# A change to a kernel

A Trainium2 kernel in raw Bass. Each change is traced through the code before it is run; then its result is given, and at the end why.

## The inputs

From the reference program:

~~~python
kernel_name = 'mk_macaron_d2_jaxref_r8_bc55f7'
~~~

The reference program's inputs, by name, type and shape:

~~~text
L0_attn_x: float32 [8, 512, 128]
L0_attn_Wq: float32 [1024, 128]
L0_attn_Wk: float32 [1024, 128]
L0_attn_Wv: float32 [1024, 128]
L0_attn_Wo: float32 [128, 1024]
L0_attn_bo: float32 [128]
L0_ffn_w_gate: float32 [352, 128]
L0_ffn_w_up: float32 [352, 128]
L0_ffn_w_down: float32 [128, 352]
L1_attn_w_qkv: float32 [6, 128, 384]
L1_attn_w_out: float32 [6, 128, 128]
L1_attn_b_out: float32 [6, 128]
L1_attn_gamma: float32 [6, 128]
L1_attn_beta: float32 [6, 128]
L1_ffn_Wg: float32 [8, 128]
L1_ffn_W1: float32 [8, 256, 128]
L1_ffn_W2: float32 [8, 256, 128]
L1_ffn_W3: float32 [8, 128, 256]
~~~

## The kernel

This version passes the check below. Parts that the changes do not touch are left out, as marked.

~~~python
from contextlib import ExitStack
import concourse.bass as bass
from concourse import mybir
F32 = mybir.dt.float32
I32 = mybir.dt.int32
F16 = mybir.dt.float16
BF16 = mybir.dt.bfloat16
ALU = mybir.AluOpType
ACT = mybir.ActivationFunctionType
AX = mybir.AxisListType
ds = bass.ds
P = 128
NB = 8
TPB = 4
SEQ = TPB * P
NT = NB * TPB
HEADS, DH = 16, 64
# ... lines 18 to 21 left out
BLK = 16
E = 8
# ... lines 24 to 26 left out
NTILES = 2 * NT + 8
DUMP = NTILES * P
ROW = 144
LN_EPS = 1e-5
SM_EPS = 1e-10
W_ATTN = 64.0
W_MOE = 256.0
EXP_MASK = 0x7F800000
RSQRT_SEED = float(0x5F3759DF)
ROUND_TO_HALF = 1.5 * 2.0 ** 22
FLOOR = 307.0 * 2.0 ** 14
CURVE = (0.185 * 2.0 ** 22) ** 0.5
class Chain:
    def __init__(self, eng, sem, base=0):
        self.eng, self.sem, self.base, self.n = eng, sem, base, 0
    def link(self, ins):
        self.n += 1
        ins.then_inc(self.sem, 1)
        self.eng.wait_ge(self.sem, self.base + self.n)
LN_LINKS = 15
FP4_LINKS = 8
def ln_stats(nc, ch, src, w, summed=False):
# ... lines 49 to 53 left out
    even, odd = w["stats"][:, 0:n, 0:3], w["stats"][:, 0:n, 3:6]
    var, y, s, mean, gap = (w[x][:, 0:n] for x in ("var", "rstd", "tmp", "mean", "gap"))
    v.tensor_tensor(mean, even[:, :, 1], odd[:, :, 1], ALU.add)
    v.tensor_tensor(gap, even[:, :, 1], odd[:, :, 1], ALU.subtract)
    ch.link(v.scalar_tensor_tensor(out=s, in0=even[:, :, 2], scalar=P * LN_EPS, in1=odd[:, :, 2], op0=ALU.add, op1=ALU.add))
    v.tensor_scalar(mean, mean, 0.5, None, ALU.mult)
    ch.link(v.scalar_tensor_tensor(out=gap, in0=gap, scalar=0.25, in1=gap, op0=ALU.mult, op1=ALU.mult))
    ch.link(v.scalar_tensor_tensor(out=var, in0=s, scalar=1.0 / P, in1=gap, op0=ALU.mult, op1=ALU.add))
# ... lines 62 to 64 left out
        ch.link(v.scalar_tensor_tensor(out=s, in0=s, scalar=-0.5, in1=var, op0=ALU.mult, op1=ALU.mult))
        ch.link(v.scalar_tensor_tensor(out=y, in0=s, scalar=1.5, in1=y, op0=ALU.add, op1=ALU.mult))
def ln_rstd_on_pool(nc, ch, w):
    p = nc.gpsimd
    even, odd = w["stats"][:, :, 0:3], w["stats"][:, :, 3:6]
    var, y, s, mean, gap = (w[x][:] for x in ("var", "rstd", "tmp", "mean", "gap"))
# ... lines 71 to 83 left out
        last = p.tensor_tensor(y, y, s, ALU.mult)
        ch.link(last)
def ln_apply(nc, src, dst, w, first=0):
    for t in range(src.shape[1]):
        c = slice(first + t, first + t + 1)
        last = nc.vector.tensor_scalar(dst[:, t, :], src[:, t, :], w["mean"][:, c], w["rstd"][:, c], ALU.subtract, ALU.mult)
# ... lines 90 to 93 left out
def fp4_grid(nc, ch, src, q, scale, w):
    n = src.shape[1]
    nb = n // BLK
    amax, rs = w["amax"][:, 0:nb], w["rscale"][:, 0:nb]
# ... lines 98 to 100 left out
    ch.link(nc.vector.tensor_reduce(amax, blk(src), AX.X, ALU.max, apply_absolute_value=True))
# ... lines 102 to 114 left out
def fp4_ratios(nc, src, rs, ratio):
    n = src.shape[1]
    nb = n // BLK
    blk = lambda a: a.rearrange("p (b k) -> p b k", k=BLK)
    return nc.vector.tensor_tensor(blk(ratio[:, 0:n]), blk(src), rs[:, 0:nb].unsqueeze(2).to_broadcast([P, nb, BLK]), ALU.mult)
def fp4_round(nc, ch, ratio, square, q):
    ch.link(nc.vector.scalar_tensor_tensor(out=ratio, in0=square, scalar=FLOOR, in1=ratio, op0=ALU.add, op1=ALU.add))
    return nc.vector.scalar_tensor_tensor(out=q, in0=square, scalar=FLOOR, in1=ratio, op0=ALU.add, op1=ALU.subtract)
def fp4_rescale(nc, q, scale, dst):
    nb = q.shape[1] // BLK
    return nc.gpsimd.tensor_tensor(dst.rearrange("p (b k) -> p b k", k=BLK), q.rearrange("p (b k) -> p b k", k=BLK),
                                   scale.unsqueeze(2).to_broadcast([P, nb, BLK]), ALU.mult)
def ln_scratch(sb, tag, n=TPB):
    return {"stats": sb(f"{tag}_stats", [P, n, 6]), **{x: sb(f"{tag}_{x}", [P, n]) for x in ("mean", "gap", "var", "rstd", "tmp")}}
class Scope:
    def __init__(self, nc, ctx, tag):
        self.nc, self.ctx, self.tag, self.sems = nc, ctx, tag, []
    def sb(self, name, shape, dt=F32):
        return self.ctx.enter_context(self.nc.sbuf_tensor(f"{self.tag}_{name}", shape, dt))
# ... lines 134 to 136 left out
    def sem(self, name):
        self.sems.append(self.ctx.enter_context(self.nc.semaphore(f"{self.tag}_{name}")))
        return self.sems[-1]
def clear_spent(sp, mem):
    for sem in mem["spent"]:
        sp.sem_clear(sem)
def load_stage(nc, mem, dram):
    with ExitStack() as ctx:
# ... lines 145 to 147 left out
        w = {"amax": s.sb("amax", [P, 48]), "rscale": s.sb("rscale", [P, 48]),
             "ratio": s.sb("ratio", [P, 768]), "magic": s.sb("magic", [P, 768])}
# ... lines 150 to 153 left out
        zeroed, loaded, chain, q_done, dq_done, turned = (
            s.sem(n) for n in ("zeroed", "loaded", "chain", "q_done", "dq_done", "turned"))
        REST = INTER - 2 * P
        with nc.Block() as block:
            @block.sync
            def _(sp):
                sp.wait_ge(zeroed, 2)
                for i, name in enumerate(("w_gate", "w_up")):
                    dst = wgu[:, i * INTER_PAD:(i + 1) * INTER_PAD].rearrange("p (j k) -> p j k", k=P)
                    sp.dma_start(dst[:, 0:2, :], dram[name][0:2 * P, :].rearrange("(j p) k -> p j k", p=P)).then_inc(loaded, 16)
                    sp.dma_start(dst[0:REST, 2, :], dram[name][2 * P:INTER, :]).then_inc(loaded, 16)
                sp.dma_start(wd[:], dram["w_down"]).then_inc(loaded, 16)
# ... lines 166 to 169 left out
                for i, name in enumerate(("wqT", "wkT", "wvT")):
                    sp.dma_start(mem["w_attn"][:, i, :], dram[name]).then_inc(mem["attn_w_loaded"], 16)
                sp.dma_start(mem["woT"][:], dram["woT"].rearrange("(g k) n -> k g n", k=P)).then_inc(mem["attn_w_loaded"], 16)
                sp.dma_start(mem["bo"][:], dram["bo"].to_broadcast([P, P])).then_inc(mem["attn_w_loaded"], 16)
# ... lines 174 to 180 left out
            def _(pool):
                ident = mem["ident"]
                nc.gpsimd.memset(ident[:], 0.0).then_inc(dq_done, 1)
# ... lines 184 to 190 left out
                fp4_rescale(nc, q_d[:], sc_d[:], dq_d[:, 0:INTER]).then_inc(dq_done, 1)
            @block.vector
            def _(dve):
# ... lines 194 to 204 left out
                for t in range(NT):
                    nc.vector.bn_stats(mem["x_stats"][:, t, :], mem["x"][:, t, :])
            @block.tensor
            def _(pe):
                pe.wait_ge(dq_done, 2)
                for i, src in enumerate((dq_gu[:, 0:INTER_PAD], dq_gu[:, INTER_PAD:], dq_d[:])):
                    for j in range(3):
# ... lines 212 to 218 stand in the diff
    GROUPS = len(SIZES)
    UNITS = NT // UT
    GT = 4 * UT
    HALF = GT * P // 2
    group_of = [g for g, n in enumerate(SIZES) for _ in range(n)]
    halves = [n // 2 for n in SIZES]
    halves_before = [sum(halves[:g]) for g in range(GROUPS)]
    tiles_of = lambda g: slice(FIRST[g] * UT, (FIRST[g] + SIZES[g]) * UT)
    scaled_at = {FIRST[g] - 5: g for g in range(2, GROUPS)}
    ratio_at = {FIRST[g] - 4: g for g in range(2, GROUPS)}
    rounded_at = {FIRST[g] - 3: g for g in range(2, GROUPS)}
    turned_at = {FIRST[g] - 2: g for g in range(1, GROUPS)}
    SPLITS_FROM = 9
    with ExitStack() as ctx:
        s = Scope(nc, ctx, tag)
        lnw = ln_scratch(s.sb, "ln", NT)
# ... lines 235 to 240 stand in the diff
        xqT = [s.sb(f"xqT{i}", [P, GT * P]) for i in range(2)]
        silu, h = (s.sb(n, [P, UT, INTER]) for n in ("silu", "h"))
        h_amax, h_rs, h_ratio, h_square = (s.sb("h_amax", [P, UT * INTER // BLK]), s.sb("h_rs", [P, UT * INTER // BLK]),
                                           s.sb("h_ratio", [P, UT * INTER]), s.sb("h_square", [P, UT * INTER], BF16))
        hg = [s.sb(f"hg{i}", [P, UT * INTER]) for i in range(2)]
        hsc = [s.sb(f"hsc{i}", [P, UT * INTER // BLK]) for i in range(2)]
        hq = [s.sb(f"hq{i}", [P, UT, INTER_PAD]) for i in range(2)]
        hqT = [s.sb(f"hqT{i}", [P, UT, INTER_PAD]) for i in range(2)]
        gate, up, turn_h = (s.bank(n, UT) for n in ("gate", "up", "turn_h"))
        turn_x, down = s.bank("turn_x"), s.bank("down")
        (chain, known, centred, xn_done, xr_done, xs_done, xg_done, xq_done, x_turned, xqT_ready) = (s.sem(n) for n in (
            "chain", "known", "centred", "xn_done", "xr_done", "xs_done", "xg_done", "xq_done", "x_turned", "xqT_ready"))
        (gu_done, silu_done, h_done, hr_done, hs_done, hg_done, hq_done, h_turned, hqT_ready, down_done, added, padded, w_scaled,
         w_hi) = (s.sem(n) for n in ("gu_done", "silu_done", "h_done", "hr_done", "hs_done", "hg_done", "hq_done", "h_turned",
                                     "hqT_ready", "down_done", "added", "padded", "w_scaled", "w_hi"))
        with nc.Block() as block:
            @block.sync
            def _(sp):
# ... lines 259 to 261 left out
                sp.dma_start(mem["w12T"][:, :, 0:EH], dram["w1T"]).then_inc(mem["moe_w_loaded"], 16)
                sp.dma_start(mem["w12T"][:, :, EH:2 * EH], dram["w2T"]).then_inc(mem["moe_w_loaded"], 16)
                sp.dma_start(mem["w3T"][:], dram["w3T"].rearrange("e (j p) d -> p e j d", p=P)).then_inc(mem["moe_w_loaded"], 16)
                sp.dma_start(mem["wgT"][:], dram["wgT"]).then_inc(mem["moe_w_loaded"], 16)
                sp.dma_start(mem["wqkv"][:], dram["w_qkv"].rearrange("l d n -> d l n")).then_inc(mem["l1_w_loaded"], 16)
                sp.dma_start(mem["wv1T"][:], dram["wv1T"].rearrange("l c d -> c l d")).then_inc(mem["l1_w_loaded"], 16)
                sp.dma_start(mem["wout"][:], dram["w_out"].rearrange("l c j -> c l j")).then_inc(mem["l1_w_loaded"], 16)
                sp.dma_start(mem["gammaT"][:], dram["gammaT"]).then_inc(mem["l1_w_loaded"], 16)
                sp.dma_start(mem["betaT"][:], dram["betaT"]).then_inc(mem["l1_w_loaded"], 16)
                sp.dma_start(mem["boutb"][:], dram["b_out"].to_broadcast([P, DEPTH, P])).then_inc(mem["l1_w_loaded"], 16)
            @block.vector
            def _(dve):
                v = nc.vector
                ch = Chain(dve, chain)
                width = lambda g: SIZES[g] * UT * P
                flat_xn = xn[:].rearrange("p t d -> p (t d)")
                flat_h = h[:].rearrange("p t i -> p (t i)")
                def norm(g):
                    n = SIZES[g] * UT
                    ch.link(ln_apply(nc, mem["x"][:, tiles_of(g), :], xn[:, 0:n, :], lnw, tiles_of(g).start))
# ... lines 282 to 297 stand in the diff
                    dve.wait_ge(down_done, n + 1)
                    xt = mem["x"][:, n * UT:(n + 1) * UT, :]
                    v.scalar_tensor_tensor(out=xt, in0=down[:, 0:UT * P].rearrange("p (t d) -> p t d", d=P), scalar=0.5,
                                           in1=xt, op0=ALU.mult, op1=ALU.add).then_inc(added, 1)
                def stats(first, last):
                    dve.wait_ge(added, last)
                    for t in range(first * UT, last * UT):
# ... lines 305 to 319 stand in the diff
                    dve.wait_ge(silu_done, n + 1)
                    ch.link(v.tensor_tensor(h[:], silu[:], up[:, :, 0:INTER], ALU.mult))
# ... lines 322 to 325 left out
                    fp4_ratios(nc, flat_h, h_rs, h_ratio).then_inc(hr_done, 1)
# ... lines 327 to 339 left out
                for n in range(UNITS - 3, UNITS):
                    add(n)
                    stats(counted, n + 1)
                    counted = n + 1
            @block.gpsimd
            def _(pool):
# ... lines 346 to 358 stand in the diff
                        x_rescale(rounded_at[n])
                    pool.wait_ge(hg_done, n + 1)
                    if n >= 2:
                        pool.wait_ge(h_turned, n - 1)
                    nc.gpsimd.tensor_tensor(
                        hq[i][:, :, 0:INTER].rearrange("p t (b k) -> p t b k", k=BLK),
                        hg[i][:].rearrange("p (t b k) -> p t b k", t=UT, k=BLK),
                        hsc[i][:].rearrange("p (t b) -> p t b", t=UT).unsqueeze(3)
                        .to_broadcast([P, UT, INTER // BLK, BLK]), ALU.mult).then_inc(hq_done, 1)
                    k, phase = divmod(n - SPLITS_FROM, 2)
                    if phase == 1 and 0 <= k < len(splits):
                        src, hi, lo, scale = splits[k]
                        pool.wait_ge(w_hi, k + 1)
                        nc.gpsimd.tensor_tensor(lo, src, hi, ALU.subtract)
            @block.scalar
            def _(act):
                def silu_gate(n):
                    act.wait_ge(gu_done, n + 1)
                    nc.scalar.activation(silu[:], gate[:, :, 0:INTER], ACT.Silu).then_inc(silu_done, 1)
                def h_squares(n):
# ... lines 379 to 385 stand in the diff
                    act.wait_ge(h_turned, n + 1)
                    nc.scalar.copy(hqT[n % 2][:], turn_h[:, :, 0:INTER_PAD]).then_inc(hqT_ready, 1)
                def x_out(g, j):
                    act.wait_ge(x_turned, halves_before[g] + j + 1)
# ... lines 390 to 397 stand in the diff
                            done = nc.scalar.activation(xn[:, k, :], mem["x"][:, c, :], ACT.Identity, bias=shift[:, c:c + 1])
                            if k == n - 1:
                                done.then_inc(centred, 1)
                                act.wait_ge(centred, g - 1)
                        else:
# ... lines 403 to 417 stand in the diff
                    for j in range(halves[turned_at[n]] if n in turned_at else 0):
                        x_out(turned_at[n], j)
# ... lines 420 to 430 left out
                    if 0 <= k < len(splits):
                        src, hi, lo, scale = splits[k]
                        if phase == 0:
                            if k == 0:
                                act.wait_ge(*w_loaded)
                            nc.scalar.mul(src, src, scale).then_inc(w_scaled, 1)
                        else:
                            act.wait_ge(w_scaled, k + 1)
                            nc.scalar.copy(hi, src).then_inc(w_hi, 1)
                h_out(UNITS - 1)
            @block.tensor
            def _(pe):
                def gate_up(n):
                    g = group_of[n]
                    u = n - FIRST[g]
                    if u % 2 == 0:
                        pe.wait_ge(xqT_ready, halves_before[g] + u // 2 + 1)
                    for t in range(UT):
                        lhs = xqT[g % 2][:, (u * UT + t) * P:(u * UT + t + 1) * P]
                        nc.tensor.matmul(gate[:, t, 0:INTER], lhs, mem["wguT"][:, 0:INTER], start=True, stop=True)
# ... lines 451 to 462 stand in the diff
                    pe.wait_ge(hq_done, n + 1)
                    if n:
                        pe.wait_ge(hqT_ready, n)
                    for t in range(UT):
                        for j in range(3):
                            last = nc.tensor.transpose(turn_h[:, t, j * P:(j + 1) * P], hq[i][:, t, j * P:(j + 1) * P],
                                                       mem["ident"][:])
# ... lines 470 to 499 left out
def norm_stage(nc, mem, tag, summed=False):
    with ExitStack() as ctx:
# ... lines 502 to 509 left out
        chain, known, xn_dve, xn_act, t_done, x_hi, x_lo = (s.sem(n) for n in (
            "chain", "known", "xn_dve", "xn_act", "t_done", "x_hi", "x_lo"))
        cols = lambda b: slice(b * SEQ, (b + 1) * SEQ)
        with nc.Block() as block:
# ... lines 514 to 517 left out
            def _(dve):
                ch = Chain(dve, chain)
                ln_stats(nc, ch, mem["x"][:], lnw, summed)
                nc.vector.scalar_tensor_tensor(out=shift[:], in0=lnw["mean"][:], scalar=-1.0, in1=lnw["rstd"][:], op0=ALU.mult,
                                               op1=ALU.mult).then_inc(known, 1)
# ... lines 523 to 539 left out
            def _(act):
# ... lines 541 to 543 left out
                act.wait_ge(known, 1)
                for b in range(NB):
                    if b >= RING:
                        act.wait_ge(t_done, b - RING + 1)
                    for t in (1, 3):
                        c = b * TPB + t
                        last = nc.scalar.activation(xn[b % RING][:, t, :], mem["x"][:, c, :], ACT.Identity, bias=shift[:, c:c + 1],
                                                    scale=lnw["rstd"][:, c:c + 1])
# ... lines 552 to 556 left out
            def _(pe):
                for b in range(NB):
# ... lines 559 to 561 left out
                        pe.wait_ge(x_lo, b - RING + 1)
                    for t in range(TPB):
# ... lines 564 to 570 stand in the diff
        RING = 3
        M_UNIT = 64.0
        HALF = SEQ // 2
        QUAD = P // 4
        high_of = [[s.sb(f"high_{n}{i}", [P, SEQ], F16) for i in range(RING)] for n in "qk"]
        low_of = [[s.sb(f"low_{n}{i}", [P, SEQ], F16) for i in range(RING)] for n in "qk"]
        vv = [s.sb(f"v{i}", [P, TPB, P]) for i in range(2)]
        pT = [s.sb(f"pT{i}", [P, 2, TPB, SEQ]) for i in range(2)]
        psum = [mem["w_attn"][:, i, :].rearrange("p (h q) -> p h q", h=2) for i in range(2)]
        total, packed, rinv = mem["w_attn"][:, 2, 0:HALF], mem["w_attn"][:, 2, HALF:SEQ], mem["w_attn"][:, 2, SEQ:2 * SEQ]
        nmax = s.sb("nmax", [P, P])
        own = s.sb("own", [P, TPB])
        mdiag = s.sb("mdiag", [P, TPB, P], F16)
# ... lines 584 to 598 stand in the diff
        PERIODS = range(-2, PAIRS_ALL + 3)
        with nc.Block() as block:
            @block.sync
            def _(sp):
                clear_spent(sp, mem)
                for g in range(PAIRS_ALL):
                    sp.wait_ge(packed_done, g + 1)
                    if g:
                        sp.wait_ge(o_done, g)
                    for head in range(2):
                        for half in range(2):
                            first = (2 * head + half) * QUAD
                            for to in (head * DH, head * DH + QUAD):
                                sp.dma_start(rinv[to:to + QUAD, half * HALF:(half + 1) * HALF], packed[first:first + QUAD, :])\
                                  .then_inc(rinv_in, 16)
            @block.gpsimd
            def _(pool):
                for g in range(PAIRS_ALL):
                    if g >= 2:
                        pool.wait_ge(sums_done, g - 1)
                    for kt in range(1, TPB):
                        for head in range(2):
# ... lines 621 to 625 left out
                            done = nc.gpsimd.tensor_tensor(acc, before, pT[g % 2][:, head, kt, :], ALU.add)
                            done.then_inc(chain if kt < TPB - 1 else added, 1)
                    if g % PAIRS == 3:
                        xt = mem["x"][:, g // PAIRS * TPB:(g // PAIRS + 1) * TPB, :]
                        nc.gpsimd.tensor_tensor(xt, xt, mem["bo"][:].unsqueeze(1).to_broadcast([P, TPB, P]), ALU.add)\
                          .then_inc(biased, 1)
                    k, phase = divmod(g - 2, 2)
                    if phase == 0 and 0 <= k < len(splits):
# ... lines 634 to 641 stand in the diff
                    for head in range(2):
                        dve.wait_ge(s_done, 8 * g + 2 * qt + head + 1)
                        nc.vector.tensor_reduce(nmax[:, head * DH + qt:head * DH + qt + 1], score[head][:], AX.X, ALU.max, negate=True)\
# ... lines 645 to 652 left out
                def low(g, which):
# ... lines 654 to 656 left out
                    scale = (DH ** -0.5 / W_ATTN, 1.0 / W_ATTN)[which]
                    nc.vector.scalar_tensor_tensor(out=low_of[which][g % RING][:], in0=proj[:], scalar=scale,
                                                   in1=high_of[which][g % RING][:], op0=ALU.mult, op1=ALU.subtract).then_inc(lo_done, 1)
                def invert(g):
                    dve.wait_ge(total_done, g + 1)
                    if g:
                        dve.wait_ge(rinv_in, 16 * R_DMAS * g)
                    nc.vector.reciprocal(packed, total).then_inc(packed_done, 1)
                def normalise(g):
                    dve.wait_ge(pv_done, g + 1)
                    dve.wait_ge(rinv_in, 16 * R_DMAS * (g + 1))
                    if g >= 2:
                        dve.wait_ge(out_done, g - 1)
                    nc.vector.tensor_tensor(oT[g % 2][:], pv[:], rinv, ALU.mult).then_inc(o_done, 1)
                def add_x(b):
                    dve.wait_ge(out_done, (b + 1) * PAIRS)
                    dve.wait_ge(biased, b + 1)
                    xt = mem["x"][:, b * TPB:(b + 1) * TPB, :]
                    nc.vector.tensor_tensor(xt, out[:].rearrange("p (t d) -> p t d", d=P), xt, ALU.add).then_inc(x_added, 1)
                    dve.wait_ge(x_added, b + 1)
# ... lines 677 to 681 left out
                nc.vector.tensor_tensor(own[:], mem["ident"][:, 0:TPB], mem["ident"][:, DH:DH + TPB], ALU.add)\
# ... lines 683 to 686 left out
                for g in PERIODS:
# ... lines 688 to 698 left out
                        invert(g - 1)
                    if live(g + 1):
# ... lines 701 to 706 stand in the diff
            @block.scalar
            def _(act):
                def high(g, which):
# ... lines 710 to 712 left out
                    scale = (DH ** -0.5 / W_ATTN, 1.0 / W_ATTN)[which]
                    nc.scalar.mul(high_of[which][g % RING][:], proj[:], scale).then_inc(hi_done, 1)
                def values_in(g):
                    act.wait_ge(v_done, g + 1)
                    if g >= 2:
                        act.wait_ge(pv_done, g - 1)
                    nc.scalar.mul(vv[g % 2][:].rearrange("p t d -> p (t d)"), proj[:], 1.0 / W_ATTN).then_inc(v_out, 1)
                def exp(g, kt):
                    if kt == 0 and g >= 2:
                        act.wait_ge(pv_done, g - 1)
# ... lines 723 to 726 left out
                def total_out(g):
                    act.wait_ge(sums_done, g + 1)
                    if g:
                        act.wait_ge(packed_done, g)
                    nc.scalar.activation(total, sums[:, 0:HALF], ACT.Copy, bias=SM_EPS).then_inc(total_done, 1)
                def split(k, phase):
                    src, hi, lo, scale = splits[k]
                    if phase == 0:
                        if k == 0:
                            act.wait_ge(mem["moe_w_loaded"], 16 * 4)
                        nc.scalar.mul(src, src, scale).then_inc(w_scaled, 1)
# ... lines 738 to 743 stand in the diff
                    if live(g + 2):
                        high(g + 2, 0)
                    if live(g):
                        exp(g, 1)
                    if live(g - 1):
# ... lines 749 to 754 stand in the diff
                        high(g + 2, 1)
                    if live(g):
# ... lines 757 to 759 left out
            def _(pe):
# ... lines 761 to 770 left out
                def max_turned(g):
# ... lines 772 to 774 left out
                    if g >= 2:
                        pe.wait_ge(total_done, g - 1)
                    nc.tensor.transpose(max_bank, nmax[:], mem["ident"][:]).then_inc(m_done, 1)
# ... lines 778 to 821 left out
                def add_up(g):
                    pe.wait_ge(added, 2 * (g + 1))
                    if g:
                        pe.wait_ge(total_done, g)
                    pe.wait_ge(m_out, min(g + 2, PAIRS_ALL))
                    for head in range(2):
                        for half in range(2):
                            first = (2 * head + half) * QUAD
                            last = nc.tensor.matmul(sums[first:first + QUAD, 0:HALF], ones[:],
                                                    psum[g % 2][:, head, half * HALF:(half + 1) * HALF], start=True, stop=True)
                    last.then_inc(sums_done, 1)
                def values(g, kt):
                    if kt == 0:
                        pe.wait_ge(v_out, g + 1)
                        if g:
                            pe.wait_ge(o_done, g)
# ... lines 838 to 840 left out
                    if kt == TPB - 1:
                        last.then_inc(pv_done, 1)
                def output(g):
                    pair = g % PAIRS
                    pe.wait_ge(o_done, g + 1)
                    if pair == 0 and g:
                        pe.wait_ge(x_added, g // PAIRS)
# ... lines 848 to 851 left out
                    last.then_inc(out_done, 1)
# ... lines 853 to 885 left out
def expert_stage(nc, mem, tag, out=None, summed=False, sums=False):
# ... lines 887 to 894 left out
    with ExitStack() as ctx:
# ... lines 896 to 907 left out
        before = s.sb("before", [P, CHUNKS + 1, E], F16)
# ... lines 909 to 915 left out
        reach, first = s.sb("reach", [1, NTILES, E]), s.sb("first", [1, NTILES, E])
# ... lines 917 to 946 left out
        with nc.Block() as block:
            @block.sync
            def _(sp):
# ... lines 950 to 960 left out
                ahead = [rows_of(0), rows_of(1)]
# ... lines 962 to 1020 left out
            def _(dve):
# ... lines 1022 to 1056 left out
                def norm(c):
                    part = {n: a[:, chunk(c)] for n, a in lnw.items()}
                    ln_stats(nc, ch, mem["x"][:, chunk(c), :], part, summed)
                    for b in range(c * CB, (c + 1) * CB):
                        for t in range(b * TPB, (b + 1) * TPB):
                            last = v.tensor_scalar(rows[0][:, t, 0:P], mem["x"][:, t, :], lnw["mean"][:, t:t + 1], lnw["rstd"][:, t:t + 1],
                                                   ALU.subtract, ALU.mult)
                        last.then_inc(xn_done, 1)
# ... lines 1065 to 1184 left out
            def _(pe):
# ... lines 1186 to 1211 left out
                            last = nc.tensor.transpose(turned[b % 2][:, t * P:(t + 1) * P], rows[0][:, b * TPB + t, 0:P], mem["ident"][:])
# ... lines 1213 to 1227 left out
                def turn_x(n):
# ... lines 1229 to 1232 left out
                        last = nc.tensor.transpose(xb[:, t * P:(t + 1) * P], xin[n % RING][:, t, 0:P], mem["ident"][:])
# ... lines 1234 to 1298 left out
                        last = nc.tensor.matmul(whole, mem["ident"][:], rows[k][:, tiles(b), 0:P], start=(k == 0), stop=(k == 1))
                    last.then_inc(both, 1)
        mem["spent"] = s.sems
def linear_attn_stage(nc, mem, tag):
    with ExitStack() as ctx:
# ... lines 1304 to 1328 left out
        with nc.Block() as block:
# ... lines 1330 to 1333 left out
            def _(dve):
# ... lines 1335 to 1344 left out
                def norm(s):
                    if s >= 4:
                        dve.wait_ge(th_done, s - 3)
                    dve.wait_ge(rstd_done, s // 2 + 1)
                    ln_apply(nc, ya[:, batch(s), :], xn[s % 4][:], lnw[s // 2 % 2], s % 2 * TPB).then_inc(xn_done, 1)
# ... lines 1350 to 1353 left out
                for s in SLOTS:
# ... lines 1355 to 1358 left out
                    if live(s - 4):
                        dve.wait_ge(o_done, s - 3)
                        dve.wait_ge(biased, s - 3)
# ... lines 1362 to 1382 left out
                    if live(s):
# ... lines 1384 to 1386 left out
                        nc.vector.reciprocal(kinv[:, c, :], ksum[:, c, :]).then_inc(inv_done, 1)
            @block.gpsimd
            def _(pool):
# ... lines 1390 to 1395 left out
                def rest(s):
# ... lines 1397 to 1399 left out
                    nc.gpsimd.tensor_tensor(yb, yb, mem["boutb"][:, s // NB, :].unsqueeze(1).to_broadcast([P, TPB, P]), ALU.add)\
                      .then_inc(biased, 1)
# ... lines 1402 to 1410 left out
            def _(act):
                act.wait_ge(mem["l1_w_loaded"], 16 * 6)
                for s in SLOTS:
# ... lines 1414 to 1416 left out
                    if live(s + 1):
                        l = (s + 1) // NB
                        act.wait_ge(th_done, s + 2)
                        nc.scalar.activation(hT[(s + 1) % 6][:], th[:], ACT.Identity, bias=mem["betaT"][:, l:l + 1],
                                             scale=mem["gammaT"][:, l:l + 1]).then_inc(hT_done, 1)
# ... lines 1422 to 1441 left out
            def _(pe):
                mm = nc.tensor.matmul
                pe.wait_ge(mem["l1_w_loaded"], 16 * 6)
                for s in SLOTS:
# ... lines 1446 to 1456 left out
                            last = nc.tensor.transpose(th[:, tiles[t]], xn[(s + 1) % 4][:, t, :], mem["ident"][:])
# ... lines 1458 to 1476 left out
                            last = nc.tensor.transpose(etb[:, tiles[t]], eq[(s - 1) % 2][:, tiles[t]], mem["ident"][:])
# ... lines 1478 to 1484 left out
                    if live(s - 3):
# ... lines 1486 to 1490 left out
                        last.then_inc(o_done, 1)
# ... lines 1492 to 1505 left out
def macaron_kernel(nc, dram, out, stages):
    with ExitStack() as ctx:
# ... lines 1508 to 1510 left out
        mem = {
            "x": s.sb("x", [P, NT, P]), "ident": s.sb("ident", [P, P]),
            "rank": s.sb("rank", [P, E]), "x_stats": s.sb("x_stats", [P, NT, 6]),
            "wguT": s.sb("wguT", [P, 2 * INTER]), "wdT": s.sb("wdT", [P, INTER_PAD]),
            "woT": s.sb("woT", [P, PAIRS, P]), "bo": s.sb("bo", [P, P]),
            "w12T": s.sb("w12T", [P, E, 2 * EH]), "w12_16": s.sb("w12_16", [P, 2, E, 2 * EH], F16),
# ... lines 1517 to 1522 stand in the diff
            "w_attn": row_store[1][:, 0:3 * HEADS * DH].rearrange("p (i n) -> p i n", i=3),
            "w_attn16": row_store[1][:, 3 * HEADS * DH:].bitcast(F16).rearrange("p (i a n) -> p i a n", i=3, a=2),
            "spare": first_use[:, NT * P:],
            "rows": [row_store[0][:], row_store[1][:, 0:NT * ROW].rearrange("p (t c) -> p t c", c=ROW)],
            "dram_rows": nc.dram_tensor("by_expert", [E * REGION + P, ROW], F32, kind="Internal").ap(),
            "dram_y_all": nc.dram_tensor("by_token", [DUMP + 2 * NT * P, P], F32, kind="Internal").ap(),
# ... lines 1529 to 1533 left out
        w3, w3_16 = mem["w3T"], mem["w3_16"]
        moe_splits = [(w12[:, e, :], w12_16[:, 0, e, :], w12_16[:, 1, e, :], W_MOE) for e in range(E)]
        moe_splits += [(w3[:, e:e + 2], w3_16[:, e:e + 2, :, 0, :], w3_16[:, e:e + 2, :, 1, :], W_MOE) for e in range(0, E, 2)]
# ... lines 1537 to 1543 stand in the diff
            "store": lambda: store_stage(nc, mem, out_tiles),
        }
        for name in stages:
            run[name]()
STAGES = ("load", "ffn0", "norm0", "attn", "ffn1", "moe0", "lin", "moe1", "finish")
# ... lines 1549 to 1562 left out
def kernel(**inputs):
# ... lines 1564 to 1567 left out
    dram = {n: nc.dram_tensor(f"in_{n}", a.shape, mybir.dt.from_np(a.dtype), kind="ExternalInput").ap()
# ... lines 1569 to 1573 left out
~~~

## The check

Each version is built for the chip and then run in the instruction-level simulator with its race detector on. The run must end, and the outputs must be finite and agree with the reference within bounds. A version can fail by a data race, a semaphore race, a deadlock, NaN or inf, wrong values, a read of memory that it has not written, or a refusal by the build. The simulator fills memory that was never written with NaN and refuses most reads of bytes that still belong to an earlier tile. The race detector takes semaphore waits and drains, with what follows from them, as order. Queue order serves between TensorE's matmuls and transposes, except in the row-tile case below; on another engine it does not order a compute instruction's write after an earlier compute instruction's read, whatever the distance. It also counts as data races, when nothing orders them, two engines on one PSUM bank and 32-partition quadrant, reads included; two matmuls from different row tiles of one tiling mode into one bank and quadrant; and two Pool instructions in which different Q7 cores both read or both write the same 16 partitions, the cores being counted from each operand's start partition. A wait on an engine's compute instruction covers its earlier compute instructions. Most reads of SBUF or PSUM bytes last written under another tensor's name are refused, padding included.

## Change 1, to the kernel above

~~~diff
--- before.py
+++ after.py
@@ -212,7 +212,7 @@
                         last = nc.tensor.transpose(banks[i][:, j * P:(j + 1) * P], src[:, j * P:(j + 1) * P], mem["ident"][:])
                     last.then_inc(turned, 1)
         mem["spent"] = s.sems
-def ffn_stage(nc, mem, tag, splits=(), w_loaded=None, dram=None):
+def ffn_stage(nc, mem, tag, splits=(), w_loaded=None, dram=None, ahead=None):
     UT = 2
     SIZES = (2, 4, 4, 4, 2)
     FIRST = (0, 2, 6, 10, 14)
@@ -235,6 +235,8 @@
         lnw["stats"] = mem["x_stats"]
         shift = s.sb("shift", [P, NT])
         xn, xg, xq = s.sb("xn", [P, GT, P]), s.sb("xg", [P, GT * P]), s.sb("xq", [P, GT * P])
+        READY = 0 if ahead is None else 2
+        xq_of = lambda g: ahead[:, FIRST[g] * UT * P:(FIRST[g] + SIZES[g]) * UT * P] if g < READY else xq[:]
         x_amax, x_rs, x_ratio, x_square = (s.sb("x_amax", [P, GT * P // BLK]), s.sb("x_rs", [P, GT * P // BLK]),
                                            s.sb("x_ratio", [P, GT * P]), s.sb("x_square", [P, GT * P], BF16))
         xsc = [s.sb(f"xsc{i}", [P, GT * P // BLK]) for i in range(2)]
@@ -282,16 +284,17 @@
                 def x_scales(g):
                     if g >= 2:
                         dve.wait_ge(xn_done, g - 1)
-                        dve.wait_ge(xq_done, g - 1)
+                        if g - 1 > READY:
+                            dve.wait_ge(xq_done, g - 1 - READY)
                     n = width(g)
                     fp4_scales(nc, ch, flat_xn[:, 0:n], xsc[g % 2][:, 0:n // BLK], x_amax, x_rs)
                 def x_ratios(g):
                     n = width(g)
                     fp4_ratios(nc, flat_xn[:, 0:n], x_rs, x_ratio).then_inc(xr_done, 1)
                 def x_round(g):
-                    dve.wait_ge(xs_done, g + 1)
-                    if g:
-                        dve.wait_ge(xq_done, g)
+                    dve.wait_ge(xs_done, g + 1 - READY)
+                    if g > READY:
+                        dve.wait_ge(xq_done, g - READY)
                     n = width(g)
                     fp4_round(nc, ch, x_ratio[:, 0:n], x_square[:, 0:n], xg[:, 0:n]).then_inc(xg_done, 1)
                 def add(n):
@@ -305,15 +308,16 @@
                         v.bn_stats(mem["x_stats"][:, t, :], mem["x"][:, t, :])
                 ln_stats(nc, ch, mem["x"][:], lnw, True)
                 v.tensor_scalar(shift[:], lnw["mean"][:], -1.0, None, ALU.mult).then_inc(known, 1)
-                norm(0)
-                x_scales(0)
-                x_ratios(0)
-                dve.wait_ge(xr_done, 1)
-                norm(1)
-                x_round(0)
-                x_scales(1)
-                x_ratios(1)
-                x_round(1)
+                if not READY:
+                    norm(0)
+                    x_scales(0)
+                    x_ratios(0)
+                    dve.wait_ge(xr_done, 1)
+                    norm(1)
+                    x_round(0)
+                    x_scales(1)
+                    x_ratios(1)
+                    x_round(1)
                 counted = 0
                 for n in range(UNITS):
                     i = n % 2
@@ -346,13 +350,14 @@
                 nc.gpsimd.memset(hq[0][:, :, INTER:INTER_PAD], 0.0).then_inc(padded, 1)
                 nc.gpsimd.memset(hq[1][:, :, INTER:INTER_PAD], 0.0).then_inc(padded, 1)
                 def x_rescale(g):
-                    pool.wait_ge(xg_done, g + 1)
-                    if g:
+                    pool.wait_ge(xg_done, g + 1 - READY)
+                    if g > READY:
                         pool.wait_ge(x_turned, halves_before[g])
                     n = SIZES[g] * UT * P
                     fp4_rescale(nc, xg[:, 0:n], xsc[g % 2][:, 0:n // BLK], xq[:, 0:n]).then_inc(xq_done, 1)
-                x_rescale(0)
-                x_rescale(1)
+                if not READY:
+                    x_rescale(0)
+                    x_rescale(1)
                 for n in range(UNITS):
                     i = n % 2
                     if n in rounded_at:
@@ -379,7 +384,7 @@
                     act.wait_ge(hr_done, n + 1)
                     nc.scalar.activation(h_square[:], h_ratio[:], ACT.Square, scale=CURVE).then_inc(hs_done, 1)
                 def x_squares(g):
-                    act.wait_ge(xr_done, g + 1)
+                    act.wait_ge(xr_done, g + 1 - READY)
                     n = SIZES[g] * UT * P
                     nc.scalar.activation(x_square[:, 0:n], x_ratio[:, 0:n], ACT.Square, scale=CURVE).then_inc(xs_done, 1)
                 def h_out(n):
@@ -390,8 +395,8 @@
                     nc.scalar.copy(xqT[g % 2][:, j * HALF:(j + 1) * HALF], turn_x[:]).then_inc(xqT_ready, 1)
                 def norm(g, first, last):
                     n, start = SIZES[g] * UT, tiles_of(g).start
-                    if first == 0:
-                        act.wait_ge(xr_done, g)
+                    if first == 0 and g > READY:
+                        act.wait_ge(xr_done, g - READY)
                     for k in range(first, min(last, 2 * n)):
                         c = start + k % n
                         if k < n:
@@ -403,15 +408,20 @@
                             done = nc.scalar.activation(xn[:, k - n, :], xn[:, k - n, :], ACT.Identity, scale=lnw["rstd"][:, c:c + 1])
                             if k == 2 * n - 1:
                                 done.then_inc(xn_done, 1)
-                act.wait_ge(known, 1)
-                x_squares(0)
-                x_out(0, 0)
-                x_squares(1)
-                norm(2, 0, GT)
+                if READY:
+                    x_out(0, 0)
+                else:
+                    act.wait_ge(known, 1)
+                    x_squares(0)
+                    x_out(0, 0)
+                    x_squares(1)
+                    norm(2, 0, GT)
                 silu_gate(0)
                 for n in range(UNITS):
+                    if n == 0 and READY:
+                        act.wait_ge(known, 1)
                     if n == 0:
-                        norm(2, GT, 2 * GT)
+                        norm(2, 0 if READY else GT, 2 * GT)
                     h_squares(n)
                     if n + 1 < UNITS:
                         silu_gate(n + 1)
@@ -451,12 +461,15 @@
                         last = nc.tensor.matmul(up[:, t, 0:INTER], lhs, mem["wguT"][:, INTER:2 * INTER], start=True, stop=True)
                     last.then_inc(gu_done, 1)
                 def turn(g, j):
-                    pe.wait_ge(xq_done, g + 1)
+                    if g < READY:
+                        pe.wait_ge(mem["ahead_done"], 3)
+                    else:
+                        pe.wait_ge(xq_done, g + 1 - READY)
                     if halves_before[g] + j:
                         pe.wait_ge(xqT_ready, halves_before[g] + j)
                     for t in range(GT // 2):
                         c = j * HALF + t * P
-                        last = nc.tensor.transpose(turn_x[:, t * P:(t + 1) * P], xq[:, c:c + P], mem["ident"][:])
+                        last = nc.tensor.transpose(turn_x[:, t * P:(t + 1) * P], xq_of(g)[:, c:c + P], mem["ident"][:])
                     last.then_inc(x_turned, 1)
                 def turn_units(n):
                     i = n % 2
@@ -564,7 +577,7 @@
                         last = nc.tensor.transpose(turned[b % RING][:, t * P:(t + 1) * P], xn[b % RING][:, t, :], mem["ident"][:])
                     last.then_inc(t_done, 1)
         mem["spent"] = s.sems
-def attn_stage(nc, mem, tag, splits=()):
+def attn_stage(nc, mem, tag, splits=(), ahead=None):
     with ExitStack() as ctx:
         s = Scope(nc, ctx, tag)
         PAIRS_ALL = NB * PAIRS
@@ -584,15 +597,26 @@
         unit = s.sb("unit", [P, P], F16)
         oT = [s.sb(f"oT{i}", [P, SEQ]) for i in range(2)]
         ones = mem["spare"][:, 0:QUAD]
+        EARLY = 3
+        early_ln = ln_scratch(s.sb, "early_ln", EARLY * TPB)
+        early_ln["stats"] = mem["x_stats"][:, 0:EARLY * TPB, :]
+        early_shift = s.sb("early_shift", [P, EARLY * TPB])
+        early_xn, early_ratio, early_xg = s.sb("early_xn", [P, TPB, P]), s.sb("early_ratio", [P, SEQ]), s.sb("early_xg", [P, SEQ])
+        early_square = s.sb("early_square", [P, SEQ], BF16)
+        early_amax, early_rs, early_sc = (s.sb(f"early_{n}", [P, SEQ // BLK]) for n in ("amax", "rs", "sc"))
+        KNOWN_AT = 28
+        EARLY_AT = {KNOWN_AT + 6 + 7 * b: b for b in range(EARLY)}
         score = [s.bank(f"score{i}") for i in range(2)]
         turned = [s.bank(f"turned{i}") for i in range(2)]
         pv, sums, proj, out = (s.bank(n) for n in ("pv", "sums", "proj", "out"))
         max_bank = sums[:, HALF:HALF + P]
         (set_up, qk_done, v_done, hi_done, lo_done, v_out, s_done, s_read, m_done, m_out, t_done, exp_done, chain, added,
-         sums_done, total_done, packed_done, rinv_in, pv_done, o_done, out_done, biased, x_added, w_scaled, w_hi) = (s.sem(n) for n in (
+         sums_done, total_done, packed_done, rinv_in, pv_done, o_done, out_done, biased, x_added, w_scaled, w_hi, early_known, early_centred, early_xn_done,
+         early_ratio_done, early_square_done, early_xg_done, early_links) = (s.sem(n) for n in (
              "set_up", "qk_done", "v_done", "hi_done", "lo_done", "v_out", "s_done", "s_read", "m_done", "m_out", "t_done",
              "exp_done", "chain", "added", "sums_done", "total_done", "packed_done", "rinv_in", "pv_done", "o_done", "out_done",
-             "biased", "x_added", "w_scaled", "w_hi"))
+             "biased", "x_added", "w_scaled", "w_hi", "early_known", "early_centred", "early_xn_done", "early_ratio_done",
+             "early_square_done", "early_xg_done", "early_links"))
         R_DMAS = 8
         halves = (slice(0, DH), slice(DH, P))
         live = lambda g: 0 <= g < PAIRS_ALL
@@ -634,8 +658,55 @@
                         src, hi, lo, scale = splits[k]
                         pool.wait_ge(w_hi, k + 1)
                         nc.gpsimd.tensor_tensor(lo, src, hi, ALU.subtract)
+                    b = EARLY_AT.get(g - 6)
+                    if b is not None:
+                        pool.wait_ge(early_xg_done, b + 1)
+                        fp4_rescale(nc, early_xg[:], early_sc[:], ahead[:, b * SEQ:(b + 1) * SEQ]).then_inc(mem["ahead_done"], 1)
             @block.vector
             def _(dve):
+                early_chain = Chain(dve, early_links)
+                def early_stats(quarter):
+                    v, link = nc.vector, early_chain.link
+                    even, odd = early_ln["stats"][:, :, 0:3], early_ln["stats"][:, :, 3:6]
+                    var, y, s2, mean, gap = (early_ln[x][:] for x in ("var", "rstd", "tmp", "mean", "gap"))
+                    if quarter == 0:
+                        v.tensor_tensor(mean, even[:, :, 1], odd[:, :, 1], ALU.add)
+                        v.tensor_tensor(gap, even[:, :, 1], odd[:, :, 1], ALU.subtract)
+                        link(v.scalar_tensor_tensor(out=s2, in0=even[:, :, 2], scalar=P * LN_EPS, in1=odd[:, :, 2], op0=ALU.add, op1=ALU.add))
+                        link(v.tensor_scalar(mean, mean, 0.5, None, ALU.mult))
+                        return
+                    if quarter == 1:
+                        link(v.scalar_tensor_tensor(out=gap, in0=gap, scalar=0.25, in1=gap, op0=ALU.mult, op1=ALU.mult))
+                        link(v.scalar_tensor_tensor(out=var, in0=s2, scalar=1.0 / P, in1=gap, op0=ALU.mult, op1=ALU.add))
+                        link(v.tensor_scalar(y.bitcast(I32), var.bitcast(I32), -0.5, RSQRT_SEED, ALU.mult, ALU.add))
+                        return
+                    link(v.tensor_tensor(s2, y, y, ALU.mult))
+                    link(v.scalar_tensor_tensor(out=s2, in0=s2, scalar=-0.5, in1=var, op0=ALU.mult, op1=ALU.mult))
+                    link(v.scalar_tensor_tensor(out=y, in0=s2, scalar=1.5, in1=y, op0=ALU.add, op1=ALU.mult))
+                    if quarter == 4:
+                        v.tensor_scalar(early_shift[:], mean, -1.0, None, ALU.mult).then_inc(early_known, 1)
+                def early(g):
+                    if 0 <= g - KNOWN_AT < 5:
+                        early_stats(g - KNOWN_AT)
+                    flat = early_xn[:].rearrange("p t d -> p (t d)")
+                    if (b := EARLY_AT.get(g)) is not None:
+                        dve.wait_ge(early_xn_done, b + 1)
+                        early_chain.link(nc.vector.tensor_reduce(early_amax[:], flat.rearrange("p (b k) -> p b k", k=BLK), AX.X, ALU.max,
+                                                                 apply_absolute_value=True))
+                    elif (b := EARLY_AT.get(g - 1)) is not None:
+                        if b:
+                            dve.wait_ge(mem["ahead_done"], b)
+                        early_chain.link(nc.vector.tensor_scalar(early_sc[:], early_amax[:], 1.0 / 6.0, 1e-12, ALU.mult, ALU.max))
+                        early_chain.link(nc.vector.reciprocal(early_rs[:], early_sc[:]))
+                    elif EARLY_AT.get(g - 2) is not None:
+                        fp4_ratios(nc, flat, early_rs, early_ratio).then_inc(early_ratio_done, 1)
+                    elif (b := EARLY_AT.get(g - 4)) is not None:
+                        dve.wait_ge(early_square_done, b + 1)
+                        early_chain.link(nc.vector.scalar_tensor_tensor(out=early_ratio[:], in0=early_square[:], scalar=FLOOR, in1=early_ratio[:],
+                                                                        op0=ALU.add, op1=ALU.add))
+                    elif (b := EARLY_AT.get(g - 5)) is not None:
+                        nc.vector.scalar_tensor_tensor(out=early_xg[:], in0=early_square[:], scalar=FLOOR, in1=early_ratio[:],
+                                                       op0=ALU.add, op1=ALU.subtract).then_inc(early_xg_done, 1)
                 def neg_max(g, qt):
                     if qt == 0 and g:
                         dve.wait_ge(m_done, g)
@@ -701,6 +772,7 @@
                         neg_max(g + 1, 2)
                     if live(g + 2):
                         low(g + 2, 1)
+                    early(g)
                     if live(g + 1):
                         neg_max(g + 1, 3)
                         max_rows(g + 1)
@@ -738,6 +810,30 @@
                     else:
                         act.wait_ge(w_scaled, k + 1)
                         nc.scalar.copy(hi, src).then_inc(w_hi, 1)
+                def early(g):
+                    b = EARLY_AT.get(g + 2)
+                    if b is not None:
+                        if b == 0:
+                            act.wait_ge(early_known, 1)
+                        else:
+                            act.wait_ge(early_ratio_done, b)
+                        for t in range(TPB):
+                            c = b * TPB + t
+                            done = nc.scalar.activation(early_xn[:, t, :], mem["x"][:, c, :], ACT.Identity, bias=early_shift[:, c:c + 1])
+                        done.then_inc(early_centred, 1)
+                    b = EARLY_AT.get(g + 1)
+                    if b is not None:
+                        act.wait_ge(early_centred, b + 1)
+                        for t in range(TPB):
+                            c = b * TPB + t
+                            done = nc.scalar.activation(early_xn[:, t, :], early_xn[:, t, :], ACT.Identity, scale=early_ln["rstd"][:, c:c + 1])
+                        done.then_inc(early_xn_done, 1)
+                    b = EARLY_AT.get(g - 3)
+                    if b is not None:
+                        act.wait_ge(early_ratio_done, b + 1)
+                        if b:
+                            act.wait_ge(early_xg_done, b)
+                        nc.scalar.activation(early_square[:], early_ratio[:], ACT.Square, scale=CURVE).then_inc(early_square_done, 1)
                 for g in PERIODS:
                     if live(g):
                         exp(g, 0)
@@ -749,6 +845,7 @@
                         total_out(g - 1)
                     if 0 <= g < 2 * len(splits):
                         split(*divmod(g, 2))
+                    early(g)
                     if live(g):
                         exp(g, 2)
                     if live(g + 2):
@@ -1517,6 +1614,7 @@
             "w3_16": s.sb("w3_16", [P, E, EH // P, 2, P], F16), "w3T": s.sb("w3T", [P, E, EH // P, P]), "wgT": s.sb("wgT", [P, E]),
             "wqkv": s.sb("wqkv", [P, DEPTH, 3 * P]), "wv1T": s.sb("wv1T", [P, DEPTH, P]), "wout": s.sb("wout", [P, DEPTH, P]),
             "gammaT": s.sb("gammaT", [P, DEPTH]), "betaT": s.sb("betaT", [P, DEPTH]), "boutb": s.sb("boutb", [P, DEPTH, P]),
+            "ahead": s.sb("ahead", [P, 3 * SEQ]), "ahead_done": s.sem("ahead_done"),
             "x_loaded": s.sem("x_loaded"), "attn_w_loaded": s.sem("attn_w_loaded"), "moe_w_loaded": s.sem("moe_w_loaded"),
             "l1_w_loaded": s.sem("l1_w_loaded"), "stored": s.sem("stored"),
             "xT": first_use[:, 0:NT * P].bitcast(F16).rearrange("p (a n) -> p a n", a=2),
@@ -1537,7 +1635,7 @@
         run = {
             "load": lambda: load_stage(nc, mem, dram),
             "ffn0": lambda: ffn_stage(nc, mem, "f0", attn_splits, (mem["attn_w_loaded"], 16 * 5), dram), "norm0": lambda: norm_stage(nc, mem, "n0", True),
-            "attn": lambda: attn_stage(nc, mem, "at", moe_splits), "ffn1": lambda: ffn_stage(nc, mem, "f1"),
+            "attn": lambda: attn_stage(nc, mem, "at", moe_splits, mem["ahead"]), "ffn1": lambda: ffn_stage(nc, mem, "f1", ahead=mem["ahead"]),
             "moe0": lambda: expert_stage(nc, mem, "m0", summed=True, sums=True),
             "lin": lambda: linear_attn_stage(nc, mem, "la"),
             "moe1": lambda: expert_stage(nc, mem, "m1", out_tiles, summed=True), "finish": lambda: finish_stage(nc, mem),
~~~

### Trace

1. The hunks in order.
- `ffn_stage` gains `ahead`. With it, `READY` is 2 and `xq_of(g)` selects columns of `ahead`.
- Vector in the ffn: waits on `xq_done` and `xs_done` shift by `READY`, and the group 0 and 1 prologue is skipped.
- Pool in the ffn: `xg_done` and `xq_done` counts shift, and two `x_rescale` calls are skipped.
- Scalar in the ffn: `xr_done` waits shift, the prologue is cut to `x_out(0, 0)`, and `norm(2, ...)` runs whole at n = 0.
- Tensor in the ffn: `turn` waits on `ahead_done` >= 3 for g < 2 and reads `xq_of(g)`.
- `attn_stage`: new `early_*` SBUF tensors, seven semaphores, `KNOWN_AT = 28`, `EARLY_AT`.
- Attention Pool: `fp4_rescale` into `ahead` at `EARLY_AT.get(g - 6)`.
- Attention Vector: `early_stats` and `early(g)`, called between `low(g + 2, 1)` and `neg_max(g + 1, 3)`.
- Attention Scalar: `early(g)`, called between `split` and `exp(g, 2)`.
- `mem` gains `ahead` [P, 1536] and `ahead_done`; the `run` table passes `ahead` to "attn" and "ffn1".

2. Do the columns of `ahead` match? The writer uses `ahead[:, b * SEQ:(b + 1) * SEQ]` for b = 0, 1, 2: 0:512, 512:1024, 1024:1536. The reader for g = 0 takes 0 to 2·2·128 = 512. For g = 1 it takes 2·256 = 512 to 6·256 = 1536. Tiles 0 to 3 and 4 to 11 are exactly the three batches. `turn(0, 0)` reads c = 0 to 511, and `turn(1, 1)` reads c = 512 to 1023 inside a 1024-column view. This closes.

3. Are the shifted counts of the ffn consistent? With `READY` = 2 the first Vector group is g = 2. `x_scales(2)` waits `xn_done` >= 1; the `xq_done` wait is skipped since 1 > 2 is false. `x_scales(3)` skips it too, and `x_scales(4)` waits `xq_done` >= 1, which is group 2's rescale, the previous user of `xsc[0]`. `x_squares(2)` waits `xr_done` >= 1, `x_round(2)` waits `xs_done` >= 1, `x_rescale(2)` waits `xg_done` >= 1, and `turn(2, j)` waits `xq_done` >= 1. Each is the first increment by group 2.
The `xq` buffer's WAR: `x_rescale(2)` waits `x_turned` >= `halves_before[2]` = 3, harmless as groups 0 and 1 no longer read `xq`. The `centred` wait is `g - 1`, so 1 for group 2, unchanged because groups 0 and 1 never incremented it. These counts close.

4. Early periods: `EARLY_AT` = {34: 0, 41: 1, 48: 2}. For b = 0:
- Scalar centres at g = 32 (`EARLY_AT.get(g + 2)`), scales at g = 33.
- Vector reduces at g = 34, makes scales at 35, ratios at 36.
- Scalar squares at g = 37.
- Vector rounds at 38 and 39; Pool rescales at g = 40.
- The statistics run at g - 28 = 0 to 4, that is g = 28 to 32, and `early_known` is incremented only where `quarter == 4`, at g = 32.

5. Are the Vector statistics ordered among themselves? At quarter 0, `mean` and `gap` are written, then a link on `s2` covers both, and `mean` is scaled under its own link. Quarter 1 links `gap`, `var` and `y` in turn. Quarters 2, 3 and 4 link all three Newton steps. The Trainium skill's VectorE page says a same-engine read after write needs a semaphore, and each dependent pair has one. The final `early_shift` write reads `mean`, linked earlier. This closes. The `x_stats` writes that precede it are in left-out lines, so that order cannot be read here.

6. Suspicion: can Scalar's wait on `early_known` be met, since both ends sit in period 32? Scalar's order in one period, from the printed context, is: `exp(g, 0)`, `high(g + 2, 0)`, `exp(g, 1)`, `total_out(g - 1)`, `split`, `early(g)`, `exp(g, 2)`, then `if live(g + 2):` with `high(g + 2, 1)`. At g = 32, `early(32)` finds b = 0 and runs `act.wait_ge(early_known, 1)`. Nothing later on Scalar issues until that passes, `high(34, 1)` included.

7. Vector's order in period 32: `... neg_max(g + 1, 2)`, `if live(g + 2): low(g + 2, 1)`, `early(g)`, `neg_max(g + 1, 3)`. So `low(34, 1)` stands before the `early(32)` that increments `early_known`. `low(34, 1)` takes `in1=high_of[which][g % RING][:]`, that is `high_of[1][1]`, whose writer is Scalar's `high(34, 1)`: `nc.scalar.mul(high_of[which][g % RING][:], proj[:], scale).then_inc(hi_done, 1)`.
The wait at the head of `low` is in left-out lines. The passing kernel must have one that covers `high(34, 1)`, because the read is across engines and the version before the change was free of races. `high(34, 1)` is issued only in Scalar's period 32, as `g + 2` = 34 is hit once.

8. The cycle: Scalar at `early_known` >= 1 waits for Vector's `early(32)`. Vector's `early(32)` is behind `low(34, 1)`. `low(34, 1)` waits for `high(34, 1)`, which is behind Scalar's `early(32)`. Could an earlier increment of `early_known` break it? The only one is in `if quarter == 4`, at g = 32. Could `high(34, 1)` run ahead? The wait is in Scalar's own stream before it. The pair 34 is live, since `PAIRS_ALL` is 64. No timing avoids this; the stop is certain.

9. Do the other cross-engine waits have the same shape? Vector g = 34 waits `early_xn_done` from Scalar g = 33. Scalar g = 37 waits `early_ratio_done` from Vector g = 36. Vector g = 38 waits `early_square_done` from Scalar g = 37. Scalar g = 39 (b = 1) waits `early_ratio_done` >= 1 from period 36. Pool at g = 40 waits `early_xg_done` from Vector g = 39. Vector g = 42 waits `ahead_done` >= 1 from Pool g = 40. Each producer is at least one period earlier, so only period 32 ties.

10. Reuse of early buffers: `early_xn` is rewritten at g = 39 after `early_ratio_done` >= 1, which follows the reads by ratio and reduce. `early_sc` is rewritten at g = 42 after `ahead_done`, and `early_square` at g = 44 after `early_xg_done`. `early_xg` is rewritten at g = 46, after Vector's own wait at g = 42 on `ahead_done` >= 1. These close. Pool operands are all SBUF, so legal. The SBUF total cannot be formed from the printed allocations.

11. Weighing: the ffn counts and the buffer hand-offs hold. The one fault is the same-period tie on `early_known` at g = 32, met midway through attention on every schedule and before any later early work. The left-out wait in `low` is the only unseen link, and its data dependence is printed. The forecast is a deadlock of Scalar and Vector, followed by Tensor, Pool and Sync.

Verdict before the run: it deadlocks (chance of passing: 4 in 100).

### Result

The version deadlocked.

~~~text
DeadlockException: Deadlock detected!
simulate(): machine quiescent with 39 timeline(s) still parked — deadlock:
  core 0 I-10914: parked on SemWait { wait: SyncWait { sync_type: semaphore, id: 154, ant_name: Some("at_exp_done"), wait_mode: sem_ge_imm, wait_value: Some(261), wait_reg: None }, receive_overhead_ns: 29 }
  core 0 I-1846: parked on SemWait { wait: SyncWait { sync_type: semaphore, id: 159, ant_name: Some("at_packed_done"), wait_mode: sem_ge_imm, wait_value: Some(33), wait_reg: None }, receive_overhead_ns: 0 }
  core 0 I-2743: parked on SemWait { wait: SyncWait { sync_type: semaphore, id: 154, ant_name: Some("at_exp_done"), wait_mode: sem_ge_imm, wait_value: Some(261), wait_reg: None }, receive_overhead_ns: 8 }
  core 0 I-4438: parked on SemWait { wait: SyncWait { sync_type: semaphore, id: 146, ant_name: Some("at_hi_done"), wait_mode: sem_ge_imm, wait_value: Some(70), wait_reg: None }, receive_overhead_ns: 11 }
  core 0 I-6546: parked
~~~

## Trying a fix

Steps 6 to 8 found this. `at_hi_done` >= 70 is 2·34 + 2, `high(34, 1)`; both waits for `at_exp_done` >= 261 = 8·32 + 5 fit `exp(32, 2)`, likely. Both stand behind Scalar's `early_known` wait. The printed message is cut before any `early_known` line. Centring must start after period 32.

~~~diff
--- before.py
+++ after.py
@@ -606,5 +606,5 @@
         early_amax, early_rs, early_sc = (s.sb(f"early_{n}", [P, SEQ // BLK]) for n in ("amax", "rs", "sc"))
         KNOWN_AT = 28
-        EARLY_AT = {KNOWN_AT + 6 + 7 * b: b for b in range(EARLY)}
+        EARLY_AT = {KNOWN_AT + 7 + 7 * b: b for b in range(EARLY)}
         score = [s.bank(f"score{i}") for i in range(2)]
         turned = [s.bank(f"turned{i}") for i in range(2)]
~~~

`EARLY_AT` becomes 35, 42 and 49, so Scalar centres first at period 33, after Vector's `early(32)` has incremented `early_known`. In period 32 Scalar reaches `high(34, 1)` freely. All other early distances stay, and Pool ends at g = 55, below 64. No count or space changes. The remaining risk is a second fault behind the stop: the left-out time of the last `x_stats` write of batch 2, or a count in the second ffn. Chance of passing: 86 in 100.

The patched version passed the check.

The run confirms that starting the first centring at period 33 lets the program end with right values; the patched version was not run on a chip. The patch cures the fault and keeps the whole change, giving up one period of earliness. "Centring must start after period 32" is too strong: moving Scalar's `early(g)` below `high(g + 2, 1)` would likely serve too, though that rests on left-out waits and was not run.

## Why change 1 failed

The deciding rule is that an engine stopped at a semaphore wait issues nothing behind it, so two waits that each stand ahead of the increment the other needs can never be met. It shows in the code's two queues. Before the change, Scalar's queue had no `early_known` wait ahead of `high(g + 2, 1)`, so Vector's `low(g + 2, 1)` was always supplied. A chip would be harmed too: the Trainium skill's page on debugging hangs names unsatisfiable semaphore waits as a cause.

The trace in hindsight. Steps 6 to 8 decided it. One statement outside their cycle is false: step 3 says that `x_rescale(2)` waits `x_turned` >= 3. The wait stands under `if g > READY:`, and 2 > 2 is false, so it is skipped. That is harmless, because groups 0 and 1 are read from `ahead` and not from `xq`. Recounted: 34 % 3 = 1, the columns 0:512 and 512:1536, the value `halves_before[2]` = 3, and the period table of steps 4 and 9 all hold for the failing version. Step 7 inferred the wait at the head of `low` from left-out lines; a waiter parked on `at_hi_done` >= 70 fits it. The 64 of step 8 rests on `PAIRS`, whose definition is left out; `HEADS, DH = 16, 64` suggests 8, likely. The order of the `x_stats` writes, left open in step 5, and the unformed SBUF total are settled for the simulator and build by the patched version. Step 3's shifted counts and step 10's reuse also ran there without a report.

To carry over. When work is interleaved into per-period loops on two engines, place each new wait and its increment in both queues and follow the existing hand-offs between them. A wait on the same period's increment deadlocks if the producer's earlier work needs something the waiter issues later.
